# A change to a kernel

A Trainium2 kernel in raw Bass. Each change is traced through the code before it is run; then its result is given, and at the end why.

## The inputs

The reference program's inputs, by name, type and shape:

~~~text
L0_attn_a_x: float32 [16, 256, 128]
L0_attn_a_A_log: float32 [4, 64]
L0_attn_a_Dp: float32 [4, 128]
L0_attn_a_W_in: float32 [4, 512, 128]
L0_attn_a_b_in: float32 [4, 512]
L0_attn_a_W_xp: float32 [4, 64, 256]
L0_attn_a_b_xp: float32 [4, 64]
L0_attn_a_W_dt: float32 [4, 128, 256]
L0_attn_a_b_dt: float32 [4, 128]
L0_attn_a_W_out: float32 [4, 128, 256]
L0_attn_a_b_out: float32 [4, 128]
L0_attn_a_W_qkv: float32 [4, 384, 128]
L0_attn_a_b_qkv: float32 [4, 384]
L0_attn_a_W_ao: float32 [4, 128, 128]
L0_attn_a_b_ao: float32 [4, 128]
L0_attn_a_g1: float32 [4, 128]
L0_attn_a_be1: float32 [4, 128]
L0_attn_a_g2: float32 [4, 128]
L0_attn_a_be2: float32 [4, 128]
L0_attn_a_W_f1: float32 [4, 512, 128]
L0_attn_a_b_f1: float32 [4, 512]
L0_attn_a_W_f2: float32 [4, 128, 512]
L0_attn_a_b_f2: float32 [4, 128]
L0_attn_b_Wq: float32 [128, 128]
L0_attn_b_bq: float32 [128]
L0_attn_b_Wk: float32 [128, 128]
L0_attn_b_bk: float32 [128]
L0_attn_b_Wv: float32 [128, 128]
L0_attn_b_bv: float32 [128]
L0_attn_b_Wo: float32 [128, 128]
L0_attn_b_bo: float32 [128]
L0_attn_b_sample_idx: int32 [35]
L0_ffn_router_w: float32 [128, 16]
L0_ffn_expert_bias: float32 [16]
L0_ffn_shared_w1: float32 [1, 128, 512]
L0_ffn_shared_w2: float32 [1, 128, 512]
L0_ffn_shared_w3: float32 [1, 512, 128]
L0_ffn_routed_w1: float32 [16, 128, 128]
L0_ffn_routed_w2: float32 [16, 128, 128]
L0_ffn_routed_w3: float32 [16, 128, 128]
~~~

## The kernel

This version passes the check below. Parts that the changes do not touch are left out, as marked.

~~~python
from contextlib import ExitStack
import concourse.bass as bass
from concourse import mybir
F32 = mybir.dt.float32
F32R = mybir.dt.float32r
I32 = mybir.dt.int32
ALU = mybir.AluOpType
ACT = mybir.ActivationFunctionType
AX = mybir.AxisListType
ds = bass.ds
P = 128
BATCH, SEQ, D = 16, 256, 128
TOK = BATCH * SEQ
CH = 512
NC = TOK // CH
LAYERS, STATES, HEADS, DH = 4, 64, 16, 8
# ... lines 17 to 34 left out
ROWS = 112
PICKS = TOP * HEADS
TILES = PICKS // ROWS
# ... lines 38 to 46 left out
for _name, _n in (("wq", D), ("wk", D), ("wv", D), ("wo", 2 * D), ("bvb", D), ("bq", 1), ("bk", 1), ("bo", 1),
# ... lines 48 to 54 left out
def build_program(nc, x_d, mw_d, xp_d, tw_d, w12_d, gw_d, idx_d, out_d):
    ctx = ExitStack()
    with ctx:
# ... lines 58 to 94 left out
        def T(name, k=0, n=None):
            a, m = TW[name]
            return tw[:, a + k:a + k + (m if n is None else n)]
# ... lines 98 to 171 left out
        before = at("before", [P, ntile], where=w)
# ... lines 173 to 200 left out
        sqh = at("sqh", [P, 2, P], F32R, where=w)
        sql = at("sql", [P, 2, P], F32R, where=w)
        skt = at("skt", [P, 2, SEQ], where=w)
        svx = at("svx", [P, 3, 2, D + 2], where=w)
        soh = at("soh", [P, 2, PICKS], F32R, where=w)
        soht = at("soht", [ROWS, 2, TILES, SEQ], F32R, where=w)
        sqbd = at("sqbd", [P, PICKS], where=w)
        spr = at("spr", [ROWS, TILES, SEQ], where=w)
        spt = at("spt", [P, 2 * TILES, ROWS], where=w)
        sobd = at("sobd", [ROWS, TILES, D], where=w)
        sobh = at("sobh", [ROWS, TILES, D], F32R, where=w)
        sobl = at("sobl", [ROWS, TILES, D], F32R, where=w)
        sctx = at("sctx", [P, SEQ], where=w)
        srr = at("srr", [ROWS, BATCH, SEQ], where=w)
        sxc = at("sxc", [P, 2, SEQ], where=w)
        rank_t = at("rank_t", [P, 2, 2, P], where=w)
        headrep = at("headrep", [P, ROWS // HEADS, HEADS], where=w)
        headrow = at("headrow", [ROWS, D], where=w)
        step16 = at("step16", [ROWS, ROWS // HEADS - 1], where=w)
        first7 = at("first7", [ROWS, TILES], where=w)
        row16 = at("row16", [ROWS, 1], where=w)
        rowrank = at("rowrank", [ROWS, TILES], where=w)
        steps35 = at("steps35", [P, TOP], where=w)
        smx = at("smx", [ROWS, TILES], where=w)
        snm = at("snm", [ROWS, TILES], where=w)
        srec = at("srec", [ROWS, TILES], where=w)
# ... lines 227 to 239 left out
        hmx = at("hmx", [P, 4, 2, HEADS], where=w)
        hrow = at("hrow", [P, 2, 2, SEQ], where=w)
        hhl = at("hhl", [P, 2, 2, HEADS], F32R, where=w)
# ... lines 243 to 252 left out
        headmask = at("headmask", [P, HEADS], where=w)
        kbd = at("kbd", [P, 2, HEADS, SC], where=w)
        qf = at("qf", [P, 2, SEQ], where=w)
        mxq = at("mxq", [P, 2, 2, HEADS], where=w)
        mall = at("mall", [P, 2, BATCH, HEADS], where=w)
# ... lines 258 to 264 left out
        ps = ctx.enter_context(nc.psum_tensor("ps", [P, 8, CH], F32))
# ... lines 266 to 268 left out
        rank_d = nc.dram_tensor("rank_scratch", (BATCH * HEADS, SEQ), F32, kind="Internal").ap()
        counted = {}
        def counter(name, n=1):
            s = sem(name)
            counted[s.name] = (s, n)
            return s
# ... lines 275 to 295 left out
        dve_step = sem("dve_step")
# ... lines 297 to 330 left out
        m3_sum = counter("m3_sum")
        m3_y = counter("m3_y")
        m3_out = counter("m3_out")
        m3_skip = counter("m3_skip")
        m3_res = counter("m3_res")
        f_h = counter("f_h", 4)
        f_g = counter("f_g", 4)
        f_low = counter("f_low", 2)
        f_acc = counter("f_acc", 2)
        f_out = counter("f_out")
        add_res = counter("add_res")
        e_h = counter("e_h")
        e_g = counter("e_g")
        e_s = counter("e_s")
        e_m = counter("e_m")
        e_w = counter("e_w")
        e_hi = counter("e_hi")
        e_lo = counter("e_lo")
        e_xh = counter("e_xh")
        e_xl = counter("e_xl")
        e_ev = counter("e_ev")
        e_t = counter("e_t")
        e_out = counter("e_out")
        slots_in = [counter(f"slots_in{k}", 16) for k in range(2)]
        rows_out = [sem(f"rows_out{k}") for k in range(4)]
        hd_xs = counter("hd_xs")
        hd_qk = counter("hd_qk")
        hd_q = counter("hd_q", 2)
        hd_hi = counter("hd_hi")
        hd_parts = counter("hd_parts")
        hd_spill = counter("hd_spill", 16)
        hd_scat = counter("hd_scat", 64)
        hd_am = counter("hd_am", 16)
        hd_max = [counter(f"hd_max{k}", 8 - 4 * k) for k in range(2)]
        hd_red = counter("hd_red", 4)
        hd_mhi = counter("hd_mhi")
        hd_mlo = counter("hd_mlo")
        hd_tp = counter("hd_tp")
        hd_mt = counter("hd_mt")
        hd_mx = counter("hd_mx", 32)
        hd_sc = counter("hd_sc", 8)
        hd_exp = counter("hd_exp", 8)
        hd_vp = counter("hd_vp")
        hd_v = counter("hd_v")
        hd_pv = counter("hd_pv", 4)
        hd_raw = counter("hd_raw")
        hd_sel = counter("hd_sel")
        hd_ln = counter("hd_ln")
        hd_rec = counter("hd_rec")
        hd_on = counter("hd_on")
        hd_aop = counter("hd_aop")
        hd_ao = counter("hd_ao")
        hd_bp = counter("hd_bp")
        hd_bo = counter("hd_bo")
        b_kbd = counter("b_kbd")
        sb_qk = counter("sb_qk")
        sb_v = counter("sb_v")
        sb_ga = counter("sb_ga")
        sb_sc = counter("sb_sc", 3)
        sb_pt = counter("sb_pt", 3)
        sb_o = counter("sb_o")
        sb_cx = counter("sb_cx")
        sb_out = counter("sb_out")
        sb_k = counter("sb_k")
        sb_vx = counter("sb_vx")
        sb_exp = counter("sb_exp", TILES)
        sb_ptc = counter("sb_ptc", 3)
        sb_ctx = counter("sb_ctx")
        sb_ql = counter("sb_ql")
        sb_oh = counter("sb_oh")
        sb_qbd = counter("sb_qbd")
        sb_nm = counter("sb_nm")
        sb_oht = counter("sb_oht")
        sb_obd = counter("sb_obd")
        sb_obh = counter("sb_obh")
        sb_obl = counter("sb_obl")
        sb_xc = counter("sb_xc")
        sb_rank = sem("sb_rank")
        sb_mean = sem("sb_mean")
        rows_in = [sem(f"rows_in{k}") for k in range(2)]
        b_q = counter("b_q")
        b_qf = counter("b_qf")
        b_s = counter("b_s", 2)
        b_mx = counter("b_mx", 2)
        b_m = counter("b_m", 2)
        def nth(s, c, k=0):
            n = counted[s.name][1]
            return n * c + (n * CREDIT + k + 1)
        def every(s, c):
            n = counted[s.name][1]
            return n * c + n * (CREDIT + 1)
        SETUP, LN0, SPLIT, STAGE_A, LN_B, EXP_F2 = range(6)
        def passed(eng, n):
            eng.wait_ge(phase_done, 4 * n + 4)
        def gate(eng, n):
            eng.drain().then_inc(phase_done, 1)
# ... lines 427 to 432 stand in the diff
            return l * 2 + 4
        def in_block(n, c, k):
            return n * (SHARED * NC + BATCHES) + (c * SHARED + k)
        def in_batch(n, g):
            return g + (n * (SHARED * NC + BATCHES) + SHARED * NC)
        def in_chunk(n, c):
            return c + n * (NC + BATCHES)
        def in_batch_x(n, g):
            return g + (n * (NC + BATCHES) + NC)
        def shared_out(n, c):
            return c + n * 2 * NC
        def routed_out(n, c):
            return c + (n * 2 * NC + NC)
        def turned(n, at, slots=False, back=False):
            return at + (n * (2 * NC + BATCHES) + (NC if slots else NC + BATCHES if back else 0))
        def joined(n, c):
            return c + (n * NC + NC)
        def evicted(n, at):
            return at + n * (NC + BATCHES)
        def products(s, size, h):
            o = ps[:, 2 * s:2 * s + 2, :].rearrange("p a (b h n) -> p a b h n", b=2, h=2)
            return o[:, :, :, h, :] if size == 4 else o[:, 0, :, h, :] if size == 2 else o[:, 0, 0, h, :]
        def packed(t, size):
            o = t[:, 0:size * P]
            return (o.rearrange("p (a b n) -> p a b n", a=2, b=2) if size == 4 else
                    o.rearrange("p (b n) -> p b n", b=2) if size == 2 else o)
        def piece_of(g):
            return next(j for j, end in enumerate(PIECE_ENDS) if FIRSTS[g] + SIZES[g] <= end)
        def piece_landed(n, j):
            return every(slots_in[j % 2], n * (len(PIECES) // 2) + j // 2)
        def rows_sent(n, k, g):
            return 16 * (n * sum(SIZES[k::4]) + (sum(SIZES[k:g + 1:4]) if g >= 0 else 0))
        def routed_step(n, event):
            return 4 * n + 1 + ["chosen", "first_set", "rest_set", "owners_set"].index(event)
        def heads(eng, step, last):
            step(0, 0, first=True, second=True)
            step(1, 1, second=True)
            with eng.Fori(0, 2) as i:
                for k in range(4):
                    step(i * 4 + (2 + k), (2 + k) % 4)
            step(10, 2)
            step(11, 3)
            step(12, 0)
            step(13, 1, n3=False)
            step(14, 2, n2=False, n3=False)
            step(15, 3, n1=False, n2=False, n3=False)
            last()
        pe_steps = {0: 1, 1: 6, "samples": 3, "rows": 4}
        act_steps = {0: 3, 1: 4}
        block = ctx.enter_context(nc.Block())
        @block.sync
        def _(sp):
            for c in range(NC):
                sp.dma_start(res[:, c * CH:(c + 1) * CH], x_d[:, c * CH:(c + 1) * CH]).then_inc(chunk_in[c], 16)
            for s, n in counted.values():
                sp.sem_inc(s, CREDIT * n)
            def load_layer(l):
                sp.dma_start(mw[:, 0:MSPLIT], mw_d[ds(l, 1), :, 0:MSPLIT].rearrange("o p n -> (o p) n"))\
                  .then_inc(load_m, 16)
                for hb in range(2):
                    sp.dma_start(wxp[:, hb, :, hb * STATES:(hb + 1) * STATES],
                                 xp_d[ds(l, 1)].rearrange("o p k n -> (o p) k n")).then_inc(load_m, 16)
            def load_network(l):
                sp.dma_start(mw[:, MSPLIT:MCOLS], mw_d[ds(l, 1), :, MSPLIT:MCOLS].rearrange("o p n -> (o p) n"))\
                  .then_inc(load_f, 16)
            def load_attention(l):
                sp.dma_start(tw[:], tw_d[ds(l, 1)].rearrange("o p n -> (o p) n")).then_inc(load_t, 16)
            sp.dma_start(idx_i[:], idx_d).then_inc(load_i, 16)
            sp.dma_start(w12raw[:], w12_d).then_inc(load_g, 16)
# ... lines 502 to 576 left out
            for b in range(BATCH):
                if b >= 2:
                    sp.wait_ge(rows_in[b % 2], 16 * (b // 2))
                sp.dma_start(srr[:, b, :], rank_d[b * HEADS:(b + 1) * HEADS, :].unsqueeze(0)
                             .broadcast_to([ROWS // HEADS, HEADS, SEQ])).then_inc(rows_in[b % 2], 16)
# ... lines 582 to 589 left out
        def _(pe):
# ... lines 591 to 726 left out
            def head_attention(l, part="middle"):
                def project_qk(b, bank=7):
                    mm(ps[:, bank, 0:SEQ], T("wq"), xa[:, ds(b * SEQ, SEQ)], start=True, stop=True)
                    mm(ps[:, bank, SEQ:CH], T("wk"), xa[:, ds(b * SEQ, SEQ)], start=True, stop=True).then_inc(hd_qk, 1)
                def project_v(b):
                    pe.wait_ge(hd_xs, nth(hd_xs, l * BATCH + b))
                    for t in range(2):
                        last = mm(ps[:, 7, t * P:(t + 1) * P], hxs[:, t * P:(t + 1) * P], T("wv"),
                                  start=True, stop=True)
                    last.then_inc(hd_vp, 1)
                def row(o, r, qt, bank=0):
                    j, g = ORDER[o] // 4, ORDER[o] % 4
                    return mm(ps[:, bank + o % 2, qt * SEQ:(qt + 1) * SEQ],
                              hqk[r][32 * g:32 * g + 24, j, 0, qt * P:(qt + 1) * P],
# ... lines 741 to 745 left out
                def first_rows(pair):
                    b, o = pair // 8, 2 * pair % HEADS
# ... lines 748 to 751 left out
                def score(s, r, kt):
                    j, g = s // 4, s % 4
                    return mm(ps[:, 2 + g, kt * SEQ:(kt + 1) * SEQ],
                              hqk[r][32 * g:32 * g + 26, j, 1, kt * P:(kt + 1) * P],
                              hqk[r][32 * g:32 * g + 26, j, 0, :], start=True, stop=True)
                def values(b, j, r):
# ... lines 758 to 762 left out
                    for kt in range(2):
                        for g in range(GROUPS):
                            last = mm(ps[32 * g:32 * g + 32, 6, (j // 2) * SEQ:(j // 2 + 1) * SEQ],
                                      hvx[r][:, kt, g, j, :], hpt[:, j, g, kt, :],
                                      start=j % 2 + kt == 0, stop=j % 2 + kt == 2)
                    last.then_inc(hd_pv, 1)
                def maxima(b):
                    pe.wait_ge(hd_mlo, nth(hd_mlo, l * BATCH + b))
                    for qt in range(2):
                        last = nc.tensor.transpose(ps[0:32, 7, qt * P:(qt + 1) * P],
                                                   hhl[:, qt].bitcast(F32).rearrange("p x h -> p (x h)"), ident[:])
# ... lines 774 to 778 left out
                def out(b):
                    pe.wait_ge(hd_on, nth(hd_on, l * BATCH + b))
                    for x in range(2):
                        last = mm(ps[:, 7, 0:SEQ], T("wo", x * D, D), hon[:, x, :], start=x == 0, stop=x == 1)
                    last.then_inc(hd_aop, 1)
                def value_bias():
                    for x in range(2):
                        last = mm(ps[:, 7, 0:1], T("wo", x * D, D), T("bv", x, 1), start=x == 0, stop=x == 1)
# ... lines 787 to 898 left out
            def tokens(n):
                for c in range(NC):
                    bank = (0, 1, 2, 3, 7)[c % 5]
                    pe.wait_ge(e_ev, nth(e_ev, evicted(n, max(c - 5, -1))))
                    for t in range(4):
                        last = nc.tensor.transpose(ps[:, bank, t * P:(t + 1) * P],
# ... lines 905 to 912 left out
            def shared(n):
                pe.wait_ge(w3_set, 2 * n + 2)
                pe.wait_ge(e_ev, nth(e_ev, evicted(n, NC - 1)))
                def up(c, u, k):
# ... lines 917 to 923 left out
                    for bank, wh, wl, done in ((0, w1h, w1l, e_h), (2, w2h, w2l, e_g)):
                        o = ps[:, bank + s, :]
# ... lines 926 to 998 left out
                    if g + 1 < BATCHES:
                        own[g + 1] = up(g + 1)
                    if g + 2 < BATCHES:
                        turn(g + 2)
                    down(g, *own[g])
            def collect(n, c):
                if c > 1:
                    pe.wait_ge(e_out, nth(e_out, routed_out(n, c - 2)))
                pe.wait_ge(add_res, nth(add_res, joined(n, c)))
                for t in range(4):
                    last = nc.tensor.transpose(ps[:, 6 + c % 2, t * P:(t + 1) * P], yback[:, c, 0, t, :], ident[:])
                last.then_inc(e_t, 1)
            def collected(c):
                if c == 0:
                    collect(0, 0)
                if c < NC - 1:
                    collect(0, c + 1)
                pe.wait_ge(e_out, nth(e_out, routed_out(0, c)))
            def experts(n):
                tokens(n)
                prefix(n)
                shared(n)
                routed(n)
                if n:
                    for c in range(NC):
                        collect(n, c)
            def choose():
                pe.wait_ge(gathered, 1)
                for g in range(2):
                    last = mm(ps[:, g, 0:8 * SC], T("wk"), xg[:, 8 * g:8 * g + 8, :], start=True, stop=True)
                last.then_inc(pe_step, 1)
                pe.wait_ge(sampled, 2)
                def project(b, u):
                    pe.wait_ge(b_qf, nth(b_qf, b - 2))
                    mm(ps[:, u, 0:SEQ], T("wq"), streams[:, ds(b * SEQ, SEQ)], start=True, stop=True).then_inc(b_q, 1)
                def sequence(b, u):
                    pe.wait_ge(b_qf, nth(b_qf, b))
                    pe.wait_ge(b_kbd, nth(b_kbd, b))
                    for qt in range(2):
                        pe.wait_ge(b_m, nth(b_m, b - 1, qt))
                        for g in range(2):
                            last = mm(ps[:, 2 + 2 * qt + g, 0:8 * SC], qf[:, u, qt * P:(qt + 1) * P],
                                      kbd[:, u, 8 * g:8 * g + 8, :], start=True, stop=True)
                        last.then_inc(b_s, 1)
                def rows(g):
                    pe.wait_ge(b_m, every(b_m, 8 * g + 7))
                    for qt in range(2):
                        last = nc.tensor.transpose(ps[:, 6, (2 * g + qt) * P:(2 * g + qt + 1) * P],
                                                   mall[:, qt, 8 * g:8 * g + 8, :], ident[:])
                    last.then_inc(pe_step, 1)
                project(0, 0)
                project(1, 1)
                with pe.Fori(0, BATCH // 4) as i:
                    for u in range(2):
                        sequence(i * 2 + u, u)
                        project(i * 2 + (u + 2), u)
                for b in range(BATCH // 2, BATCH):
                    sequence(b, b % 2)
                    if b + 2 < BATCH:
                        project(b + 2, b % 2)
                    if b == BATCH // 2:
                        rows(0)
                rows(1)
                pe.wait_ge(pool_step, cleared(LAYERS - 1) + 6)
                nc.tensor.transpose(ps[0:ROWS, 3, 0:P], headrep[:].rearrange("p r h -> p (r h)"), ident[:])\
                  .then_inc(sb_rank, 1)
                pe.wait_ge(sb_mean, 1)
                mm(ps[:, 4, 0:BATCH], T("wv"), xsum[:], start=True, stop=True).then_inc(sb_rank, 1)
            def sparse():
                def project_qk(b):
                    pe.wait_ge(sb_ql, nth(sb_ql, b - 1))
                    pe.wait_ge(sb_k, nth(sb_k, b - 1))
                    for qt in range(2):
                        at0 = b * SEQ + qt * P
                        mm(ps[:, 0, qt * P:(qt + 1) * P], xa[:, at0:at0 + P], T("wq"), start=True, stop=True)
                    mm(ps[:, 0, SEQ:CH], T("wk"), xa[:, b * SEQ:(b + 1) * SEQ], start=True, stop=True).then_inc(sb_qk, 1)
                def project_v(b):
                    pe.wait_ge(sb_xc, nth(sb_xc, b))
                    pe.wait_ge(sb_vx, nth(sb_vx, b - 1))
                    pe.wait_ge(sb_ctx, nth(sb_ctx, b - 3))
                    for kt in range(2):
                        last = mm(ps[:, 1, kt * P:(kt + 1) * P], sxc[:, b % 2, kt * P:(kt + 1) * P], T("wv"), start=True,
                                  stop=True)
                    last.then_inc(sb_v, 1)
                def gather(b):
# ... lines 1084 to 1098 stand in the diff
                                  skt[:, b % 2, :], start=True, stop=True)
                        if t in (1, 3, 4):
                            last.then_inc(sb_sc, 1)
                def turn(b):
                    s = score_bank(b)
                    for x in range(3):
                        pe.wait_ge(sb_exp, nth(sb_exp, b, min(2 * x + 1, TILES - 1)))
                        for j in range(4 * x, min(4 * x + 4, 2 * TILES)):
                            t, kt = j // 2, j % 2
                            last = nc.tensor.transpose(ps[:, s + x, (j % 4) * ROWS:(j % 4 + 1) * ROWS],
                                                       spr[:, t, kt * P:(kt + 1) * P], ident[0:ROWS, 0:ROWS])
                        last.then_inc(sb_pt, 1)
                def values(b):
                    s = score_bank(b)
# ... lines 1113 to 1120 stand in the diff
                    pe.wait_ge(sb_obl, nth(sb_obl, b))
                    pe.wait_ge(sb_oht, nth(sb_oht, b))
                    pe.wait_ge(hd_ao, nth(hd_ao, LAYERS * BATCH + b - 1))
                    if b == 0:
                        pe.wait_ge(sb_vx, nth(sb_vx, 2))
                    for t in range(TILES):
                        mm(ps[:, bank, 0:SEQ], sobh[:, t, :], soht[:, b % 2, t, :], start=t == 0, stop=False)
                        last = mm(ps[:, bank, 0:SEQ], sobl[:, t, :], soht[:, b % 2, t, :], start=False,
                                  stop=t == TILES - 1)
                    last.then_inc(sb_cx, 1)
                def out(b, bank=1, at0=0):
                    pe.wait_ge(sb_ctx, nth(sb_ctx, b))
                    if b + 3 < BATCH:
                        pe.wait_ge(sb_vx, nth(sb_vx, b + 3))
                    mm(ps[:, bank, at0:at0 + SEQ], T("wo", 0, D), sctx[:], start=True, stop=True).then_inc(sb_out, 1)
                project_qk(0)
                project_v(0)
                pe.wait_ge(mask_ready, 1)
                for g in range(2):
                    for qt in range(2):
                        last = nc.tensor.transpose(ps[:, 2, (2 * g + qt) * P:(2 * g + qt + 1) * P],
                                                   mwork[:, g, qt * P:(qt + 1) * P], ident[:])
                last.then_inc(sb_rank, 1)
                for b in range(BATCH + 1):
                    if b < BATCH:
                        gather(b)
                    if b >= 1:
                        turn(b - 1)
                    if b + 1 < BATCH:
                        project_qk(b + 1)
                    if b >= 2:
                        context(b - 2)
                    if b < BATCH:
                        scores(b)
                    if b + 1 < BATCH:
                        project_v(b + 1)
                    if b >= 1:
                        values(b - 1)
                    if b >= 2:
                        out(b - 2)
                return lambda: context(BATCH - 1, 7), lambda: out(BATCH - 1, 7, SEQ)
            gate(pe, SETUP)
            norm(0, res, ready=lambda c: pe.wait_ge(chunk_in[c], 16), hooks={"apart": None})
            gate(pe, LN0)
            gate(pe, SPLIT)
            with pe.Fori(0, LAYERS) as l:
                pe.wait_ge(load_m, l * 48 + 48)
                pe.sem_inc(waited, 1)
                m1(l)
                m2(l)
                m3(l)
                pe.wait_ge(load_t, l * 16 + 16)
                begin = head_attention(l, "begin")
                norm(l * 2 + 1, xa, ready=lambda c: pe.wait_ge(m3_res, nth(m3_res, l * NC + c)),
                     hooks={(0, 2): begin[0], (1, 0): begin[1], (1, 2): begin[2]})
                pe.wait_ge(ln_unit, every(ln_unit, l * (2 * NC) + (2 * NC - 1)))
                head_attention(l)
                end = head_attention(l, "end")
                norm(l * 2 + 2, xa, ready=lambda c: pe.wait_ge(hd_ao, nth(hd_ao, l * BATCH + c * 2 + 1)),
                     hooks={(0, 0): end[0], (0, 1): end[1]})
                pe.wait_ge(load_f, l * 16 + 16)
                pe.sem_inc(waited, 1)
                f(l)
            gate(pe, STAGE_A)
            pe.wait_ge(load_g, 32)
            norm(9, res, ready=lambda c: pe.wait_ge(add_res, nth(add_res, c)), hooks=routers(9))
            router(9, NC - 2)()
            router(9, NC - 1)()
            experts(0)
# ... lines 1190 to 1201 left out
        def _(act):
# ... lines 1203 to 1288 left out
            def head_attention(l, part="middle"):
                def evac_qk(b, bank=7):
# ... lines 1291 to 1293 left out
                    for a, bias in enumerate(("bq", "bk")):
                        A(hqk32[:, a, :], ps[:, bank, a * SEQ:(a + 1) * SEQ], ACT.Identity, bias=T(bias)).then_inc(hd_q, 1)
# ... lines 1296 to 1359 left out
                A(hbo[:], ps[:, 7, 0:1], ACT.Identity, bias=T("bo")).then_inc(hd_bo, 1)
# ... lines 1361 to 1365 left out
            def experts(n):
                act.wait_ge(pe_step, pe_steps[n])
                A(sg[:].rearrange("p t e -> p (t e)"), ps[:, 6, :], ACT.Sigmoid).then_inc(act_step, 1)
                for c in range(NC):
                    bank = (0, 1, 2, 3, 7)[c % 5]
                    act.wait_ge(e_t, nth(e_t, turned(n, c)))
                    rows = ps[:, bank, :].rearrange("p (t d) -> p t d", t=4)
# ... lines 1373 to 1423 left out
            def sparse():
                def evacuate(b):
                    act.wait_ge(sb_qk, nth(sb_qk, b))
                    act.wait_ge(sb_ga, nth(sb_ga, b - 1))
                    A(sqh[:].rearrange("p t n -> p (t n)"), ps[:, 0, 0:SEQ], ACT.Copy)
                    act.wait_ge(sb_sc, nth(sb_sc, b - 2, 2))
                    A(skt[:, b % 2, :], ps[:, 0, SEQ:CH], ACT.Identity, bias=T("bk")).then_inc(sb_k, 1)
# ... lines 1431 to 1434 left out
                def exps(b):
# ... lines 1436 to 1438 left out
                    for t in range(TILES):
                        A(spr[:, t, :], ps[0:ROWS, s + t // 2, (t % 2) * SEQ:(t % 2 + 1) * SEQ], ACT.Exp,
                          bias=snm[:, t:t + 1], scale=QSCALE).then_inc(sb_exp, 1)
                def turned_out(b):
                    s = score_bank(b)
                    act.wait_ge(sb_o, nth(sb_o, b - 1))
                    for x, n in enumerate((4, 4, 2)):
                        act.wait_ge(sb_pt, nth(sb_pt, b, x))
                        A(spt[:, 4 * x:4 * x + n, :].rearrange("p j n -> p (j n)"), ps[:, s + x, 0:n * ROWS], ACT.Copy)\
                            .then_inc(sb_ptc, 1)
                def high(b):
                    act.wait_ge(sb_obd, nth(sb_obd, b))
                    act.wait_ge(sb_cx, nth(sb_cx, b - 1))
                    A(sobh[:], sobd[:], ACT.Copy).then_inc(sb_obh, 1)
                def context(b, bank=1):
                    act.wait_ge(sb_cx, nth(sb_cx, b))
                    act.wait_ge(sb_out, nth(sb_out, b - 1))
                    A(sctx[:], ps[:, bank, 0:SEQ], ACT.Identity, bias=vmean[:, b:b + 1]).then_inc(sb_ctx, 1)
# ... lines 1457 to 1504 left out
            for g in range(2):
                A(ksg[:, 8 * g:8 * g + 8, :], ps[:, g, 0:8 * SC].rearrange("p (b s) -> p b s", s=SC), ACT.Identity,
                  bias=T("bk")).then_inc(sampled, 1)
            with act.Fori(0, BATCH // 2) as i:
                for u in range(2):
# ... lines 1510 to 1512 left out
                    A(qf[:, u, :], ps[:, u, 0:SEQ], ACT.Identity, bias=T("bq")).then_inc(b_qf, 1)
            act.wait_ge(sb_rank, 2)
            A(vmean[:], ps[:, 4, 0:BATCH], ACT.Identity, bias=T("bv", 0, 1), scale=1.0 / SEQ)
# ... lines 1516 to 1519 left out
        def _(dve):
# ... lines 1521 to 1654 left out
            def head_attention(l, part="middle"):
# ... lines 1656 to 1661 left out
                def two_maxima(b, o, r, bank=0):
# ... lines 1663 to 1665 left out
                    V.tensor_reduce(hmx[:, r].rearrange("p t (g j) -> p g t j", j=4)[:, g:g + 2, :, j],
                                    ps[:, bank:bank + 2, :].rearrange("p x (t k) -> p x t k", t=2), AX.X, ALU.max)\
# ... lines 1668 to 1673 left out
                def evac_qk(b):
# ... lines 1675 to 1677 left out
                    V.tensor_tensor(hqk32[:], ps[:, 7, :].rearrange("p (a n) -> p a n", a=2),
                                    T("bq", 0, 2).unsqueeze(2).broadcast_to([P, 2, SEQ]), ALU.add).then_inc(hd_q, 2)
# ... lines 1680 to 1709 left out
                for pair in range(12):
                    two_maxima(pair // 8, 2 * pair % HEADS, pair // 8, 2 * (pair % 3))
# ... lines 1712 to 1854 left out
            def choose():
# ... lines 1856 to 1861 left out
                link(V.tensor_tensor(rowrank[:], first7[:], row16[:].broadcast_to([ROWS, TILES]), ALU.add))
# ... lines 1863 to 1865 left out
                V.tensor_scalar(xg[:, :, SAMPLES], mxq[:, 0, 0, :], 1.0 / SAMPLES, None, ALU.mult)\
                    .then_inc(gathered, 1)
                def sequence(b, u):
                    for qt in range(2):
                        s = ps[:, 2 + 2 * qt:4 + 2 * qt, 0:8 * SC].rearrange("p g (h s) -> p g h s", s=SC)
                        dve.wait_ge(b_s, nth(b_s, b, qt))
                        dve.wait_ge(b_m, nth(b_m, b - 1, qt))
                        V.tensor_reduce(mxq[:, u, qt, :].rearrange("p (g h) -> p g h", g=2), s[:, :, :, 0:SAMPLES],
                                        AX.X, ALU.max).then_inc(b_mx, 1)
                        dve.wait_ge(b_mx, nth(b_mx, b, qt))
                        V.tensor_tensor(mall[:, qt, ds(b, 1), :].rearrange("p o (g h) -> p (o g) h", g=2),
                                        mxq[:, u, qt, :].rearrange("p (g h) -> p g h", g=2),
                                        s[:, :, :, SAMPLES], ALU.subtract).then_inc(b_m, 1)
                def rows(g):
                    dve.wait_ge(pe_step, pe_steps["rows"] + g)
                    V.tensor_copy(mwork[:, g, :], ps[:, 6, g * SEQ:(g + 1) * SEQ])
                    link(V.tensor_copy(mrow[:, g, :], ps[:, 6, g * SEQ:(g + 1) * SEQ]))
                def eight(g, rnd):
                    link(V.max(mtop[:, g, :], mwork[:, g, :]))
                    if 8 * rnd + 8 < TOP:
                        link(V.match_replace(mwork[:, g, :], mtop[:, g, :], mwork[:, g, :], -3.0e38))
                def needed(g):
                    least = mtop[:, g, (TOP - 1) % 8:(TOP - 1) % 8 + 1]
                    V.tensor_scalar(mgt[:, g, :], mrow[:, g, :], least, None, ALU.is_gt)
                    link(V.tensor_scalar(meq[:, g, :], mrow[:, g, :], least, None, ALU.is_equal))
                    V.tensor_reduce(mneed[:, g:g + 1], mgt[:, g, :], AX.X, ALU.add)
                    link(V.tensor_tensor_scan(mcum[:, g, :], meq[:, g, :], meq[:, g, :], 0.0, ALU.add, ALU.max))
                    link(V.tensor_scalar(mneed[:, g:g + 1], mneed[:, g:g + 1], -1.0, float(TOP), ALU.mult, ALU.add))
                def ranked(g):
                    link(V.scalar_tensor_tensor(mcum[:, g, :], mcum[:, g, :], mneed[:, g:g + 1], meq[:, g, :],
                                                ALU.is_le, ALU.mult))
                    link(V.tensor_tensor(mwork[:, g, :], mgt[:, g, :], mcum[:, g, :], ALU.add))
                    link(V.tensor_tensor_scan(mcum[:, g, :], mwork[:, g, :], mwork[:, g, :], 0.0, ALU.add, ALU.max))
                    return V.tensor_tensor(mwork[:, g, :], mwork[:, g, :], mcum[:, g, :], ALU.mult)
                rounds = (TOP + 7) // 8
                with dve.Fori(0, BATCH // 4) as i:
                    for u in range(2):
                        sequence(i * 2 + u, u)
                for b in range(BATCH // 2, BATCH):
                    sequence(b, b % 2)
                    step = b - BATCH // 2
                    if step == 0:
                        rows(0)
                    if step < rounds:
                        eight(0, step)
                    if step == rounds:
                        needed(0)
                    if step == rounds + 1:
                        ranked(0)
                rows(1)
                for rnd in range(rounds):
                    eight(1, rnd)
                needed(1)
                ranked(1).then_inc(mask_ready, 1)
                dve.wait_ge(sb_rank, 2)
                V.tensor_copy(headrow[:], ps[0:ROWS, 3, 0:P])
            def sparse():
                def low(b):
                    dve.wait_ge(sb_k, nth(sb_k, b))
                    V.tensor_tensor(sql[:].rearrange("p t n -> p (t n)"), ps[:, 0, 0:SEQ],
                                    sqh[:].rearrange("p t n -> p (t n)").bitcast(F32), ALU.subtract).then_inc(sb_ql, 1)
                def pick(b):
                    dve.wait_ge(sb_ga, nth(sb_ga, b - 1))
                    rank = rank_t[:, b // 8, :, (b % 8) * HEADS:(b % 8 + 1) * HEADS]
                    V.tensor_tensor(soh[:].rearrange("p t (r h) -> p t r h", h=HEADS),
                                    rank.unsqueeze(2).broadcast_to([P, 2, TOP, HEADS]),
                                    steps35[:].unsqueeze(1).unsqueeze(3).broadcast_to([P, 2, TOP, HEADS]),
                                    ALU.is_equal).then_inc(sb_oh, 1)
                def queries(b):
# ... lines 1935 to 1944 stand in the diff
                    dve.wait_ge(rows_in[b % 2], 16 * (b // 2 + 1))
                    dve.wait_ge(sb_cx, nth(sb_cx, b - 2))
                    V.tensor_tensor(soht[:, b % 2], srr[:, b, :].unsqueeze(1).broadcast_to([ROWS, TILES, SEQ]),
                                    rowrank[:].unsqueeze(2).broadcast_to([ROWS, TILES, SEQ]), ALU.is_equal)\
                        .then_inc(sb_oht, 1)
                def maxima(b):
                    s = score_bank(b)
                    for x, n in enumerate((2, 2, 1)):
                        dve.wait_ge(sb_sc, nth(sb_sc, b, x))
                        last = V.tensor_reduce(smx[:, 2 * x:2 * x + n],
                                               ps[0:ROWS, s + x, 0:n * SEQ].rearrange("p (t k) -> p t k", k=SEQ), AX.X,
                                               ALU.max)
                    link(last)
                    V.tensor_scalar(snm[:], smx[:], -QSCALE, None, ALU.mult).then_inc(sb_nm, 1)
                def divided(b):
# ... lines 1960 to 1966 stand in the diff
                                                      ALU.mult)
                    last.then_inc(sb_obd, 1)
                def low_part(b):
                    dve.wait_ge(sb_obh, nth(sb_obh, b))
                    V.tensor_tensor(sobl[:], sobd[:], sobh[:].bitcast(F32), ALU.subtract).then_inc(sb_obl, 1)
                def add(b, bank=1, at0=0):
                    dve.wait_ge(sb_out, nth(sb_out, b))
                    V.scalar_tensor_tensor(res[:, b * SEQ:(b + 1) * SEQ], ps[:, bank, at0:at0 + SEQ], T("bo"),
                                           res[:, b * SEQ:(b + 1) * SEQ], ALU.add, ALU.add).then_inc(hd_ao, 1)
                low(0)
                dve.wait_ge(sb_rank, 3)
                link(V.tensor_copy(rank_t[:].rearrange("p g t n -> p (g t n)"), ps[:, 2, :]))
                pick(0)
# ... lines 1980 to 1985 stand in the diff
                        places(b - 1)
                    if b + 1 < BATCH:
                        low(b + 1)
                    if b < BATCH:
                        maxima(b)
                    if b >= 1:
# ... lines 1992 to 1999 stand in the diff
            gate(dve, SETUP)
            norm(0, xa)
            gate(dve, LN0)
            indices()
            for n, (h_, l_) in enumerate(((w1h, w1l), (w2h, w2l))):
                dve.wait_ge(act_step, n + 1)
                V.tensor_tensor(l_.rearrange("p k n -> p (k n)"), w12raw[:, n, :],
                                h_.rearrange("p k n -> p (k n)").bitcast(F32), ALU.subtract)
            gate(dve, SPLIT)
            for u in range(2):
                parts(u, u, mxh, mxl, m1_xh, m1_xl, u)
            with dve.Fori(0, LAYERS) as l:
                dve.wait_ge(load_m, l * 48 + 48)
                dve.sem_inc(waited, 1)
                m1(l)
                m2(l)
                m3(l)
                dve.wait_ge(load_f, l * 16 + 16)
                dve.sem_inc(waited, 1)
                dve.wait_ge(load_t, l * 16 + 16)
                dve.sem_inc(waited, 1)
                norm(l * 2 + 1, gain=("g1", "be1"), hooks={"apart": None})
                head_attention(l)
                end = head_attention(l, "end")
                norm(l * 2 + 2, gain=("g2", "be2"),
                     hooks={(0, 2): end[0],
                            (1, 0): lambda: f_parts(l, 0), (1, 1): lambda: f_parts(l, 1)})
                f(l)
            gate(dve, STAGE_A)
            norm(9, xa, added=True)
            dve.wait_ge(load_g, 32)
            experts(0)
            norm(10, xa, hooks={("before", (c - 3) // 4, (c - 3) % 4): lambda c=c: add_back(0, c) for c in range(4, NC)})
            gate(dve, LN_B)
            dve.wait_ge(load_t, (LAYERS + 1) * 16)
            choose()
            norm(11, xa, hooks={(0, 0): sparse()})
            experts(1)
            gate(dve, EXP_F2)
        @block.gpsimd
        def _(pool):
            G_ = nc.gpsimd
            def weight_parts(high, low, w, step, ready):
                G_.tensor_copy(high[:], w).then_inc(split_step, 1)
                pool.wait_ge(split_step, step)
                pool.sem_inc(waited, 1)
                G_.tensor_tensor(low[:], w, high[:].bitcast(F32), ALU.subtract).then_inc(ready, 1)
            def clear_heads():
                for r in range(4):
                    G_.memset(hqk[r][:, :, 1].bitcast(F32), -1.0)
            def clear_values(l):
                for r in range(4):
                    last = G_.memset(hvx[r][:], 0.0)
                last.then_inc(pool_step, 1)
                pool.wait_ge(pool_step, cleared(l) - 1)
                pool.sem_inc(waited, 1)
                for r in range(4):
                    last = G_.memset(hvx[r][:].rearrange("p t g j c -> p (t g j c)").rearrange("p (x c) -> p x c", c=64)
                                     [:, :, 16:50:33], 1.0)
                last.then_inc(pool_step, 1)
            def head_attention(l):
                def copy_x(b):
                    B = l * BATCH + b
                    pool.wait_ge(hd_vp, nth(hd_vp, B - 1))
                    pool.sem_inc(waited, 1)
                    G_.tensor_copy(hxs[:], xa[:, ds(b * SEQ, SEQ)]).then_inc(hd_xs, 1)
                def parts(b):
                    B = l * BATCH + b
# ... lines 2068 to 2207 left out
            G_.iota(first7[:], pattern=[[ROWS // HEADS, TILES]], base=1, channel_multiplier=0,
# ... lines 2209 to 2211 left out
            G_.affine_select(out=step16[:], in_=step16[:], compare_op=ALU.is_ge, fill=0.0, base=-HEADS,
                             pattern=[[-HEADS, ROWS // HEADS - 1]], channel_multiplier=1).then_inc(pool_step, 1)
# ... lines 2214 to 2219 left out
            G_.affine_select(out=headmask[:], in_=headmask[:], compare_op=ALU.is_ge, fill=0.0, base=0,
                             pattern=[[-DH, HEADS]], channel_multiplier=1).then_inc(pool_step, 1)
            pool.wait_ge(pool_step, cleared(LAYERS - 1) + 4)
            G_.affine_select(out=headmask[:], in_=headmask[:], compare_op=ALU.is_ge, fill=0.0, base=DH - 1,
                             pattern=[[DH, HEADS]], channel_multiplier=-1).then_inc(pool_step, 1)
            pool.wait_ge(pool_step, cleared(LAYERS - 1) + 5)
            G_.tensor_copy(headrep[:], headmask[:].unsqueeze(1).broadcast_to([P, ROWS // HEADS, HEADS])).then_inc(pool_step, 1)
            pool.wait_ge(sampled, 2)
            with pool.Fori(0, BATCH // 2) as i:
                for u in range(2):
                    b = i * 2 + u
                    pool.wait_ge(b_s, nth(b_s, b - 2, 1))
                    G_.tensor_tensor(kbd[:, u], ksg[:, ds(b, 1), :].broadcast_to([P, HEADS, SC]),
                                     headmask[:].unsqueeze(2).broadcast_to([P, HEADS, SC]), ALU.mult)\
# ... lines 2234 to 2242 left out
def kernel(**inputs):
# ... lines 2244 to 2254 left out
    def blocks(w):
        return w.T.reshape(-1, P, w.shape[0]).transpose(1, 0, 2)
    def columns(v):
        return v.reshape(-1, P).T
# ... lines 2259 to 2261 left out
    for l in range(LAYERS):
        fill(mws[l], MW, win=m["W_in"][l].T, wdt=blocks(m["W_dt"][l]), wout=blocks(m["W_out"][l]), wf1=m["W_f1"][l].T,
# ... lines 2264 to 2267 left out
        wq, wk, wv = (m["W_qkv"][l][k * D:(k + 1) * D].T for k in range(3))
        bq, bk, bv = (m["b_qkv"][l][k * D:(k + 1) * D] for k in range(3))
        slots = np.arange(D).reshape(4, 4, DH).transpose(1, 0, 2).ravel()
        wo, bo = np.zeros((4, 32, 2, D), np.float32), np.zeros((4, 32, 2), np.float32)
        wo[:, :16] = m["W_ao"][l].T.reshape(4, 2, 16, D).transpose(0, 2, 1, 3)
        bo[:, :16] = bv.reshape(4, 2, 16).transpose(0, 2, 1)
        fill(tws[l], TW, wq=wq[:, slots], wk=wk[:, slots], wv=wv, wo=wo, bq=bq[slots], bk=bk[slots], bo=m["b_ao"][l],
             bv=bo)
    mws[LAYERS], xps[LAYERS] = mws[LAYERS - 1], xps[LAYERS - 1]
    fill(tws[LAYERS], TW, wq=b["Wq"].T, wk=b["Wk"].T, wv=b["Wv"].T, wo=np.concatenate([b["Wo"].T, np.zeros((D, D), np.float32)], 1),
         bq=b["bq"], bk=b["bk"], bo=b["bo"], bv=np.stack([b["bv"], b["bv"]], 1), bvb=np.broadcast_to(b["bv"], (P, D)))
# ... lines 2279 to 2283 left out
    arrays = {
        "x_in": np.ascontiguousarray(m["x"].reshape(TOK, D).T), "mw_in": mws, "xp_in": xps, "tw_in": tws,
# ... lines 2286 to 2293 left out
    return r.results[0]["out"].T.reshape(BATCH, SEQ, D)
~~~

## The check

Each version is built for the chip and then run in the instruction-level simulator with its race detector on. The run must end, and the outputs must be finite and agree with the reference within bounds. A version can fail by a data race, a semaphore race, a deadlock, NaN or inf, wrong values, a read of memory that it has not written, or a refusal by the build. The simulator fills memory that was never written with NaN and refuses most reads of bytes that still belong to an earlier tile. The race detector takes semaphore waits and drains, with what follows from them, as order. Queue order serves between TensorE's matmuls and transposes, except in the row-tile case below; on another engine it does not order a compute instruction's write after an earlier compute instruction's read, whatever the distance. It also counts as data races, when nothing orders them, two engines on one PSUM bank and 32-partition quadrant, reads included; two matmuls from different row tiles of one tiling mode into one bank and quadrant; and two Pool instructions in which different Q7 cores both read or both write the same 16 partitions, the cores being counted from each operand's start partition. A wait on an engine's compute instruction covers its earlier compute instructions. Most reads of SBUF or PSUM bytes last written under another tensor's name are refused, padding included.

## Change 1, to the kernel above

~~~diff
--- before.py
+++ after.py
@@ -427,6 +427,7 @@
             passed(eng, n)
         def sum_bank(c):
             return 4 - 4 * (c % 2)
+        VALUE_STEP, PICK_AT = 190, 384
         def score_bank(b):
             return 2 + 3 * (b % 2)
         def cleared(l):
@@ -1084,15 +1085,17 @@
                     s = score_bank(b)
                     pe.wait_ge(sb_ql, nth(sb_ql, b))
                     pe.wait_ge(sb_oh, nth(sb_oh, b))
-                    pe.wait_ge(sb_obd, nth(sb_obd, b - 2))
-                    for bank, at0, n in ((s, 0, 4 * ROWS), (s + 1, 4 * ROWS, ROWS)):
+                    pe.wait_ge(sb_ptc, nth(sb_ptc, b - 2, 2))
+                    for bank, to, at0, n in ((s + 2, 0, 0, 4 * ROWS), (s + 1, PICK_AT, 4 * ROWS, ROWS)):
                         for qt in range(2):
-                            mm(ps[:, bank, 0:n], sqh[:, qt, :], soh[:, qt, at0:at0 + n], start=qt == 0, stop=False)
-                            last = mm(ps[:, bank, 0:n], sql[:, qt, :], soh[:, qt, at0:at0 + n], start=False, stop=qt == 1)
+                            mm(ps[:, bank, to:to + n], sqh[:, qt, :], soh[:, qt, at0:at0 + n], start=qt == 0, stop=False)
+                            last = mm(ps[:, bank, to:to + n], sql[:, qt, :], soh[:, qt, at0:at0 + n], start=False,
+                                      stop=qt == 1)
                     last.then_inc(sb_ga, 1)
                 def scores(b):
                     s = score_bank(b)
                     pe.wait_ge(sb_qbd, nth(sb_qbd, b))
+                    pe.wait_ge(sb_obd, nth(sb_obd, b - 2))
                     pe.wait_ge(sb_k, nth(sb_k, b))
                     for t in range(TILES):
                         last = mm(ps[0:ROWS, s + t // 2, (t % 2) * SEQ:(t % 2 + 1) * SEQ], sqbd[:, t * ROWS:(t + 1) * ROWS],
@@ -1113,8 +1116,9 @@
                     pe.wait_ge(sb_ptc, nth(sb_ptc, b, 2))
                     pe.wait_ge(sb_vx, nth(sb_vx, b))
                     for t in range(TILES):
+                        bank, at0 = s + t * VALUE_STEP // CH, t * VALUE_STEP % CH
                         for kt in range(2):
-                            last = mm(ps[0:ROWS, s + t // 2, (t % 2) * SEQ:(t % 2) * SEQ + D + 1], spt[:, 2 * t + kt, :],
+                            last = mm(ps[0:ROWS, bank, at0:at0 + D + 1], spt[:, 2 * t + kt, :],
                                       svx[:, b % 3, kt, 0:D + 1], start=kt == 0, stop=kt == 1)
                     last.then_inc(sb_o, 1)
                 def context(b, bank=1):
@@ -1935,10 +1939,10 @@
                     s = score_bank(b)
                     dve.wait_ge(sb_ga, nth(sb_ga, b))
                     dve.wait_ge(sb_sc, nth(sb_sc, b - 1, 2))
-                    for bank, at0, n in ((s, 0, 4 * ROWS), (s + 1, 4 * ROWS, ROWS)):
+                    for bank, to, at0, n in ((s + 2, 0, 0, 4 * ROWS), (s + 1, PICK_AT, 4 * ROWS, ROWS)):
                         last = V.scalar_tensor_tensor(
                             sqbd[:, at0:at0 + n].rearrange("p (r h) -> p r h", h=HEADS),
-                            ps[:, bank, 0:n].rearrange("p (r h) -> p r h", h=HEADS), T("bq"),
+                            ps[:, bank, to:to + n].rearrange("p (r h) -> p r h", h=HEADS), T("bq"),
                             headmask[:].unsqueeze(1).broadcast_to([P, n // HEADS, HEADS]), ALU.add, ALU.mult)
                     last.then_inc(sb_qbd, 1)
                 def places(b):
@@ -1960,7 +1964,8 @@
                     s = score_bank(b)
                     dve.wait_ge(sb_o, nth(sb_o, b))
                     dve.wait_ge(sb_obl, nth(sb_obl, b - 1))
-                    o = ps[0:ROWS, s:s + 3, :].rearrange("p x n -> p (x n)").rearrange("p (t n) -> p t n", n=SEQ)
+                    o = ps[0:ROWS, s:s + 2, :].rearrange("p x n -> p (x n)")[:, 0:TILES * VALUE_STEP]\
+                        .rearrange("p (t n) -> p t n", n=VALUE_STEP)
                     link(V.reciprocal(srec[:].unsqueeze(2), o[:, 0:TILES, D:D + 1]))
                     for t in range(TILES):
                         last = V.scalar_tensor_tensor(sobd[:, t, :], o[:, t, 0:D], srec[:, t:t + 1], headrow[:], ALU.mult,
@@ -1980,6 +1985,8 @@
                 for b in range(BATCH + 1):
                     if b < BATCH:
                         queries(b)
+                    if b >= 2:
+                        low_part(b - 2)
                     if b + 1 < BATCH:
                         pick(b + 1)
                     if b >= 1:
@@ -1992,8 +1999,7 @@
                         divided(b - 1)
                     if b >= 2:
                         add(b - 2)
-                    if b >= 1:
-                        low_part(b - 1)
+                low_part(BATCH - 1)
                 return lambda: add(BATCH - 1, 7, SEQ)
             V.memset(acol[:, 3:4], EPS)
             V.memset(acol[:, 4:5], 0.0)
~~~

### Trace

1. The hunks, in the diff's order.
- Names: `VALUE_STEP, PICK_AT = 190, 384` are added.
- PE `gather`: the 448-column product moves from bank s to s+2, and the 112-column product from s+1 column 0 to s+1 column 384. The wait on `sb_obd` for b-2 becomes a wait on `sb_ptc` for b-2, k=2.
- PE `scores`: gains the wait on `sb_obd` for b-2.
- PE `values`: tile t goes to flat column 190t of banks s and s+1.
- DVE `queries`: reads the moved products.
- DVE `divided`: reads banks s and s+1 with pitch 190.
- DVE loop: `low_part(b - 2)` now follows `queries(b)`. The call at the end of the trip is gone, and `low_part(BATCH - 1)` follows the loop.

2. Sizes. `steps35` is `[P, TOP]`, and `rank_t` is matched against `TOP` by `HEADS`. With a TOP of 35, PICKS = 560 and TILES = 5. This agrees with `4 * ROWS` plus `ROWS` in the code and with `(4, 4, 2)` for 10 turned pieces. `score_bank` gives s = 2 for even b and s = 5 for odd b.

3. Does any value tile cross a bank? Flat starts are 0, 190, 380, 570, 760. `t * VALUE_STEP // CH` gives 0, 0, 0, 1, 1, and the remainders are 0, 190, 380, 58, 248. With D+1 = 129 columns the ends are 129, 319, 509, 187, 377. None passes 512, which meets the Trainium skill's PSUM rule that one matmul output stays in one bank. The `divided` view takes the first 950 of 1024 columns as 5 by 190. Its t = 3 row starts at flat 570, which is bank s+1 column 58, and its denominator is flat 698, the column `values` wrote. The addresses agree.

4. Do the picked products fit? Bank s+2 takes 0 to 448, and bank s+1 takes 384 to 496. `queries` reads `ps[:, bank, to:to + n]` with the same tuples, so all 560 columns of `sqbd` are written from the right places. The addresses in s+1 are also disjoint from the value tiles, which end at 377.

5. Accumulation bits. Each group in `gather` starts at `qt == 0` and finishes before the next group begins. `values` likewise opens and closes one tile at a time. A start in s+1 clears bits over that bank but not data, so finished values at columns 58 to 377 survive. No open group is broken.

6. First trips of the new wait. At b = 0, `nth(sb_ptc, -2, 2)` is 3·CREDIT - 3, met by the credits of 3·CREDIT. At b = 1 it is 3·CREDIT, also met. `gather(0)` now writes bank 4, where ACT reads `ps[:, 4, 0:BATCH]` for `vmean`. Could that read still run? `gather(0)` waits for `sb_ql` 0, which DVE's `low(0)` gives after `sb_k` 0. ACT gives that from `evacuate`, after the `vmean` instruction, and a wait on an engine's compute instruction covers its earlier compute instructions. That access is ordered.

7. Does the moved `low_part` close a cycle? In DVE trip b, `queries(b)` needs `sb_ga` b and `sb_sc` b-1. PE gives `sb_ga` b at the head of its trip b, before `context(b-2)`, which is what needs `sb_obl` b-2. `low_part(b-2)` then runs and frees `context(b-2)`. `divided(b-1)` waits for `sb_obl` b-2, which has come earlier in the same DVE trip. At b = 16 `low_part(14)` runs, then `divided(15)`, `add(14)`, and `low_part(15)` after the loop, before the returned `add(15)`. No printed line makes a cycle; the ACT loop is left out.

8. Are `sobd` and `sobl` safe? `divided(b-1)` rewrites `sobd` after `sb_obl` b-2, itself after `sb_obh` b-2. `low_part(b)` writes `sobl` after `sb_obh` b, and `high(b)` had waited for `sb_cx` b-1. Both reuses are ordered.

9. What does `sb_ptc` protect in `gather(b)`? It shows that ACT has read the turned tiles of b-2 out of s to s+2. But those banks then receive `values(b-2)`, which DVE reads in `divided(b-2)`. Bank s+2 no longer holds values, so its 448-column product is free. Bank s+1 still holds tiles 3 and 4. Is the write at s+1 column 384 ordered after that read?

10. Trip b = 2, s = 2. PE issues `values(0)` near the end of trip 1 into banks 2 and 3. `out` does not run in trip 1, because it needs `b >= 2`. Next comes `gather(2)`, with waits on `sb_ql` 2, `sb_oh` 2 and `sb_ptc` 0. It writes bank 4, then bank 3 columns 384 to 496, on 128 partitions. Meanwhile DVE's `divided(0)` in its trip 1 waits for `sb_o` 0, then `reciprocal` reads `o[:, 0:TILES, D:D + 1]` and `scalar_tensor_tensor` reads `o[:, t, 0:D]`. For t = 3 and 4 these are bank 3, partitions 0 to 111.

11. Could one of those waits imply `divided(0)`? `sb_oh` 2 comes from `pick(2)` in DVE trip 1, and `sb_ql` 2 from `low(2)` in the same trip. Both precede `divided(0)` on DVE. `sb_ptc` 0 must come before `values(0)` can start, so before `divided(0)`. PE's only `sb_obd` wait is now in `scores(2)`, after `gather(2)`, `turn(1)`, `project_qk(3)` and `context(0)`. `context(0)` waits for `sb_obl` 0 and is also later.

12. Could the unseen ACT order supply the missing edge? The semaphores PE waited on in trip 1 were all needed before `values(0)` issued `sb_o` 0, including `sb_vx` 1 in `project_v(2)`. None can depend on `divided(0)`. `sb_k` 2 is needed by `low(2)`, which stands before `divided(0)` on DVE, so it cannot depend on it either without a deadlock. The omitted lines therefore cannot order this pair.

13. Do disjoint columns excuse it? The Trainium skill's PSUM page says that a TensorE write and a VectorE read of one bank × quadrant collide even at disjoint columns, and that the guard goes by bank × quadrant, not by address. The check counts the same. Bank 3, quadrants 0 to 3, is touched by PE and DVE with no order. At b = 3 the same shape appears in bank 6: `divided(1)` reads it while `gather(3)` writes it, unless the left-out ACT order puts the `sb_vx` 3 that `out(0)` awaits after `high(1)`. The pair at b = 2 needs no such reservation.

14. Weighing. The column layout, the bits, the moved `low_part` and the new operands hold. The fault met first is `gather(2)` writing bank 3 without an edge from `divided(0)`. It is structural, and `sb_o` 0 releases DVE just as PE reaches `gather(2)`, so the two also meet in time. Values would probably be right by address, so the forecast is a reported PSUM bank conflict.

Verdict before the run: it fails with a data race (chance of passing: 4 in 100).

### Result

The version failed with a data race.

~~~text
PsumBankConflict: PSUM bank conflict (core 0): DVE READ(ps) and the earlier PE WRITE(ps) both use PSUM bank 3, partitions 0-31, and nothing orders them: the earlier instruction is PE instruction #9619 and engine DVE is only synchronized with PE instructions through #9611.
Prior Instruction I-6809 :  PE Matmult out=[dt.float32@ps_set+1920:[[4096, 128], [1, 112]]] in=[dt.float32r@soh_138_set+1008:[[1120, 128], [1, 112]], dt.float32r@sql_135_set+128:[[256, 128], [1, 128]]] start_tensor_calc=False stop_tensor_calc=True tile_size=(128, 128) tile_position=(0, 0)  update:S[sb_ga]++1
Current Instruction I-16262 : DVE Reciprocal wait:S[sb_obl]>=4 out=[dt.float32@srec_159_set:[[5, 112], [1, 5]]] in=[dt.float32@ps_set+1152:[[4096, 112], [190, 5]]]  update:S[dve_step]++1
~~~

## Trying a fix

Steps 9 to 13 found this fault. The PE write at `ps_set+1920` is bank 3, column 384, the last `sql` product of `gather(2)`. The DVE `Reciprocal` at `ps_set+1152` with pitch 190 is `divided(0)`. The 112-column product needs `sb_obd` b-2 before it; bank s+2 does not.

~~~diff
--- before.py
+++ after.py
@@ -1088,4 +1088,6 @@
                     pe.wait_ge(sb_ptc, nth(sb_ptc, b - 2, 2))
                     for bank, to, at0, n in ((s + 2, 0, 0, 4 * ROWS), (s + 1, PICK_AT, 4 * ROWS, ROWS)):
+                        if bank == s + 1:
+                            pe.wait_ge(sb_obd, nth(sb_obd, b - 2))
                         for qt in range(2):
                             mm(ps[:, bank, to:to + n], sqh[:, qt, :], soh[:, qt, at0:at0 + n], start=qt == 0, stop=False)
~~~

The wait covers every read of `divided(b - 2)` before PE touches bank s+1, while the 448-column product still starts early in the free bank s+2. No cycle appears: `divided(b - 2)` stands in DVE trip b-1 and needs `values(b - 2)` and `low_part(b - 3)`, both issued before. The wait in `scores` becomes redundant and harmless. The remaining risk is a fault hidden behind the first, through the moved `low_part` and the ACT order that is left out. Chance of passing: 88 in 100.

The patched version passed the check.

The run confirms that the wait orders the PE write of bank s+1 after `divided(b - 2)`, without a deadlock; the patched version was not run on a chip. The patch cures the fault and keeps the early 448-column product. Against change 1, the small product, `turn(b - 1)` and `project_qk(b + 1)` now queue behind the wait. By the printed lines, the small product and its wait could follow `turn(b - 1)` instead (untested).

## Why change 1 failed

`gather` used to wait for `sb_obd` of b-2 before either product, and that protected the value banks until `divided(b-2)` had read them.

The rule, from the check and the Trainium skill's PSUM page, is that two engines on one bank × quadrant need an order even at disjoint columns.

A chip would be harmed too if the accesses meet: the PSUM page measures `PSUM_COLLISION` and mostly wrong reads (not run here).

The trace in hindsight. The forecast of the data race was right. Steps 9 to 11 decided it, and step 13 supplied the bank rule. Step 14's "Values would probably be right by address" does not carry over to a chip, where the PSUM page reports wrong data for colliding reads. Step 14 also says that the two accesses meet in time; neither the printed lines nor the message shows that, only that nothing orders them. Step 6 put `evacuate` after the `vmean` instruction on ACT, although the call of `sparse()` there is left out. Step 7 left the ACT loop open; the patched version ran to its end, so the moved `low_part` makes no cycle there. Step 13's bank 6 case at b = 3 stays unsettled for the failing version; the patched version orders that pair as well.

To carry over. When a change weakens a wait because a PSUM buffer has moved, list every bank the guarded instructions still write and find the other engines' last accesses to each, reads and writes, by bank and quadrant and not by column.
